# A change to a kernel

A Trainium2 kernel in Tile. Each change is traced through the code before it is run; then its result is given, and at the end why.

## The inputs

The reference program's inputs, by name, type and shape:

~~~text
L0_attn_x: float32 [16, 256, 256]
L0_attn_wq_codes: float32 [256, 2048]
L0_attn_wq_scales: float32 [8, 2048]
L0_attn_bq: float32 [2048]
L0_attn_wk_codes: float32 [256, 2048]
L0_attn_wk_scales: float32 [8, 2048]
L0_attn_bk: float32 [2048]
L0_attn_wv_codes: float32 [256, 2048]
L0_attn_wv_scales: float32 [8, 2048]
L0_attn_bv: float32 [2048]
L0_attn_wo_codes: float32 [2048, 256]
L0_attn_wo_scales: float32 [64, 256]
L0_attn_bo: float32 [256]
L0_ffn_gate_weight: float32 [64, 256]
L0_ffn_Wg: float32 [64, 176, 256]
L0_ffn_Wu: float32 [64, 176, 256]
L0_ffn_Wd: float32 [64, 256, 176]
L0_ffn_Sg: float32 [352, 256]
L0_ffn_Su: float32 [352, 256]
L0_ffn_Sd: float32 [256, 352]
~~~

## The kernel

This version passes the check below. Parts that the changes do not touch are left out, as marked.

~~~python
import math
from contextlib import ExitStack
import concourse.bass as bass
import concourse.tile as tile
from concourse import mybir
from concourse._compat import with_exitstack
from concourse.masks import make_identity, make_upper_triangular
F32 = mybir.dt.float32
F32R = mybir.dt.float32r
I32 = mybir.dt.int32
U32 = mybir.dt.uint32
AF = mybir.ActivationFunctionType
ALU = mybir.AluOpType
AX = mybir.AxisListType
PSUM = bass.MemoryType.PSUM
P = 128
B, S, D = 16, 256, 256
NH, HD = 16, 128
FEAT = NH * HD
T = B * S
NC = T // P
DC = D // P
QB = 32
HPG = 4
NPC = NH // HPG
E, M, CAP, K = 64, 176, 96, 6
NG, TG, GS = 8, 3, 8
MH = M // 2
MA, MC = 112, 64
MS = 352
EPS = 1e-5
SC = 1.0 / math.sqrt(HD)
FLOOR = -87.3
EG = 4
CG = 4
MS_CH = [(0, 128), (128, 128), (256, 96)]
RW = D + 16
ME, MW = D + 1, D + 1 + K
EWB = 7
NY = 3
EY = 44
SG0 = NC // CG // 2
LOW = 0xFFF
BARRIER = (2, 2, 0, 1, 2, 3, 2, 1)
MANT = 0x7FFFFF
@with_exitstack
def block_kernel(ctx, tc, x, wq, sq, wk, sk, wv, sv, wo, so, bqk, bv, bo, gateT, wg, wu, wd, sgT, suT, sdT, out):
# ... lines 48 to 50 left out
    dram = ctx.enter_context(tc.tile_pool(name="dram", bufs=1, space=bass.MemoryType.DRAM))
    h_d = dram.tile([T, D], F32, name="h_d")
    hT_d = dram.tile([P, NC // CG, DC, CG * P], F32, name="hT_d")
    ovT_d = dram.tile([E, T], F32, name="ovT_d")
    buf_d = dram.tile([E * CAP, RW], F32, name="buf_d")
    y_ds = [dram.tile([T, D], F32, name=f"y{i}_d") for i in range(NY)]
    def sum_rows(i, c0, c1):
        return y_ds[i].rearrange("(p c) d -> p c d", p=P)[:, c0:c1, :]
    keep = ctx.enter_context(tc.tile_pool(name="keep", bufs=1))
    lastt = keep.tile([P, E], F32, name="lastt")
    ident = keep.tile([P, P], F32, name="ident")
    eps_t = keep.tile([P, 1], F32, name="eps_t")
# ... lines 63 to 65 left out
    def behind_stored(ins, g):
        for s in stored[g].values():
            tc.add_manual_dep(
                ins.ins, s.ins.name,
                mybir.DependencyInfo(mybir.DependencyClass.Sync, mybir.DependencyReason.DATA), reason="residual in place",
            )
    def layer_stats(pool, src, n, tag, out):
        st = pool.tile([P, n, 6], F32, tag=f"{tag}st", name=f"{tag}st")
        mv = pool.tile([P, n, 2], F32, tag=f"{tag}mv", name=f"{tag}mv")
        for c in range(n):
            nc.vector.bn_stats(st[:, c, :], src[:, c, :])
            nc.vector.bn_aggr(mv[:, c, :], st[:, c, :])
            if c == 1 and n > 2:
                yield
        sd = pool.tile([P, n], F32, tag=f"{tag}sd", name=f"{tag}sd")
        rs = pool.tile([P, n], F32, tag=f"{tag}rs", name=f"{tag}rs")
# ... lines 82 to 85 left out
    def attention(split):
# ... lines 87 to 89 left out
        rc = ph0.enter_context(tc.tile_pool(name="rc" + nm_, bufs=1, side="right"))
        psm = ph0.enter_context(tc.tile_pool(name="psm" + nm_, bufs=2, side="right", space=PSUM, reuse_waits="tile"))
        rt = None
        xs = rc.tile([P, NC, D], F32, name="xs")
        wp = ph1.enter_context(tc.tile_pool(name="wp" + nm_, bufs=1))
        cp = ph1.enter_context(tc.tile_pool(name="cp" + nm_, bufs=1))
        at = ph1.enter_context(tc.tile_pool(name="at" + nm_, bufs=2))
        ps = ph1.enter_context(tc.tile_pool(name="ps" + nm_, bufs=2, space=PSUM))
        tri0 = rc.tile([P, P], F32, name="tri0")
        make_upper_triangular(nc, tri0, diag=False)
        tri = rc.tile([P, P], F32R, name="tri")
        nc.vector.tensor_copy(tri, tri0)
        ones = rc.tile([P, P], F32R, name="ones")
        nc.vector.tensor_scalar(ones, tri0, 0.0, 1.0, ALU.mult, ALU.add)
        iota = rc.tile([P, E], F32, name="iota")
        nc.gpsimd.iota(iota, [[1, E]], base=0, channel_multiplier=0, allow_small_or_imprecise_dtypes=True)
        base = rc.tile([P, E], F32, name="base")
# ... lines 107 to 109 left out
        tokid = rc.tile([P, NC], F32, name="tokid")
        nc.gpsimd.iota(tokid, [[P, NC]], base=0, channel_multiplier=1, allow_small_or_imprecise_dtypes=True)
        toki = rc.tile([P, NC], I32, name="toki")
        nc.gpsimd.iota(toki, [[1, NC]], base=0, channel_multiplier=NC)
        far = rc.tile([P, 1], F32, name="far")
        nc.gpsimd.iota(far, [[0, 1]], base=8192, channel_multiplier=8192, allow_small_or_imprecise_dtypes=True)
        nc.vector.memset(lastt, 0.0)
        run = rc.tile([P, E], F32, name="run")
        nc.vector.memset(run, 0.0)
        stage = ExitStack()
        wk2 = stage.enter_context(tc.tile_pool(name="wk2" + nm_, bufs=2, side="right"))
        NR = HPG * P // QB
        under = wk2.tile([NR, HPG * P], F32, tag="sb", name="under", bufs=2)
        nc.gpsimd.iota(under, [[1, HPG * P]], base=0, channel_multiplier=-QB, allow_small_or_imprecise_dtypes=True)
        sel = wk2.tile([NR, HPG, P], wt, name="sel", bufs=1)
        from0 = wk2.tile([NR, HPG * P], F32, tag="scale", name="from0", bufs=4)
# ... lines 126 to 129 left out
        zero = cp.tile([P, 256], F32, name="zero")
        empty = cp.tile([CAP, RW], F32, name="empty")
# ... lines 132 to 134 left out
        FW = HPG * HD
# ... lines 136 to 142 left out
        def piece_of(nm, j):
            codes, scales = views[nm]
            if nm == "wo":
                return codes[:, j * HPG : (j + 1) * HPG, :], scales[j * NR : (j + 1) * NR, :]
            return codes[:, :, j * FW : (j + 1) * FW], scales[:, j * FW : (j + 1) * FW]
        def fetch(nm, j):
            codes, scales = piece_of(nm, j)
            a, f = codes.shape[1] // 2, codes.shape[2]
            s = wk2.tile([NR, FW], F32, tag="scale", name=f"s{nm}{j}", bufs=4)[0 : scales.shape[0], 0:f]
            nc.sync.dma_start(s, scales)
            cs = []
            for i in range(2):
                c = wk2.tile([P, a, f], F32, tag="codes", name=f"c{nm}{j}_{i}", bufs=7)
                nc.sync.dma_start(c, codes[:, i * a : (i + 1) * a, :])
                cs.append(c.rearrange("p a f -> p (a f)"))
            fetched[nm, j] = cs, s
        def make_piece(nm, j, on_path):
            n, f = (HPG, D) if nm == "wo" else (DC, FW)
            ws[nm, j] = wp.tile([P, n, f], wt, tag=f"{nm}{j}", name=f"{nm}{j}")
# ... lines 162 to 164 left out
            if split:
                sr = wk2.tile([NR, FW], F32R, tag="sr", name=f"sr{nm}{j}", bufs=1)[0:r, 0:f]
                nc.scalar.copy(sr, s)
                s = sr
            for i in range(2):
                half = slice(i * FW, (i + 1) * FW)
                pb = psm.tile([P, FW], F32, tag="misc", name=f"sp{nm}{j}_{i}")
# ... lines 172 to 177 left out
                else:
                    sb = wk2.tile([P, FW], F32, tag="sb", name=f"sb{nm}{j}_{i}", bufs=2)
                    nc.scalar.copy(sb, pb)
                    nc.gpsimd.tensor_mul(w[:, half], cs[i], sb)
        with tc.manual_schedule(engines={mybir.EngineType.SP}):
# ... lines 183 to 186 left out
            bqk_t = cp.tile([P, NH, 2], F32, name="bqk_t")
            nc.scalar.dma_start(bqk_t, bqk)
            bv_t = cp.tile([P, NH], F32, name="bv_t")
# ... lines 190 to 198 left out
            bo_t = rc.tile([P, D], F32, name="bo_t")
            nc.sync.dma_start(bo_t, bo.partition_broadcast(P))
            gate_t = rc.tile([P, DC, E], F32, name="gate_t")
            last_in = nc.sync.dma_start(gate_t, gateT.rearrange("(c p) e -> p c e", p=P))
        if split:
            bits = cp.tile([P, FW], I32, name="bits")
            nc.vector.memset(bits, 0)
            sc_bits = cp.tile([P, 4, P], I32, name="sc_bits")
# ... lines 207 to 211 left out
        def parts_of(pool, shape, tag, name, bufs):
            if not split:
                return [pool.tile(shape, F32, tag=tag, name=name, bufs=bufs)]
            return [pool.tile(shape, F32R, tag=f"{tag}{i}", name=f"{name}_{i}", bufs=bufs) for i in range(2)]
        def clear_slots():
            with tc.issue_after(marks[-1].ins):
                nc.vector.memset(empty[:, 0:D], 0.0)
            slots = buf_d.rearrange("(g c j) d -> j c g d", c=CAP, j=EG)
            for j in range(EG):
                nc.sync.dma_start(slots[j], empty.unsqueeze(1).to_broadcast([CAP, E // EG, RW]))
        def clear_sums(i):
            with tc.issue_after(marks[-1].ins):
                nc.vector.memset(zero, 0.0)
            c0 = 0 if i else SG0 * CG
            nc.sync.dma_start(sum_rows(i, c0, NC), zero.unsqueeze(1).to_broadcast([P, NC - c0, D]))
        in_mv = cp.tile([P, NC, 2], F32, name="in_mv")
        in_rs = cp.tile([P, NC], F32, name="in_rs")
        in_done = [0]
        def in_stats(c0, n, finish=True):
            for c in range(c0, c0 + n):
                st = at.tile([P, 6], F32, tag="inst", name=f"inst{c}")
                nc.vector.bn_stats(st, xs[:, c, :])
                nc.vector.bn_aggr(in_mv[:, c, :], st)
            if finish:
                done = slice(in_done[0], c0 + n)
                in_done[0] = c0 + n
                nc.scalar.activation(in_rs[:, done], in_mv[:, done, 1], AF.Sqrt, bias=eps_t)
                nc.vector.reciprocal(in_rs[:, done], in_rs[:, done])
        xnT = {}
        def norm_in(b):
            xn = at.tile([P, 2, D], F32, tag="xn", name=f"xn{b}")
# ... lines 243 to 247 left out
            pt = psm.tile([P, DC, S], F32, tag="misc", name=f"xnp{b}")
# ... lines 249 to 256 left out
        def project_v(b, j, c):
            if c == 0:
                vs[b, j] = at.tile([P, 2, FW], F32, tag="v", name=f"v{b}_{j}", bufs=2)
            pv = psm.tile([P, FW], F32, tag="misc", name=f"pv{b}_{j}_{c}")
            terms = [(x, dc) for dc in range(DC) for x in xnT[b]]
            for i, (x, dc) in enumerate(terms):
                nc.tensor.matmul(
                    pv, lhsT=x[:, dc, c * P : (c + 1) * P], rhs=ws["wv", j][:, dc, :],
                    start=i == 0, stop=i == len(terms) - 1,
                )
            nc.scalar.copy(vs[b, j][:, c, :], pv)
        qks, pexp, pT, oT = {}, {}, {}, {}
        marks = []
        def project_qk(b, h):
            j, o = h // HPG, (h % HPG) * HD
            pq = ps.tile([P, 2, S], F32, tag="qk", name=f"pq{b}_{h}")
            for m, w in enumerate((ws["wq", j], ws["wk", j])):
                terms = [(x, dc) for dc in range(DC) for x in xnT[b]]
                for i, (x, dc) in enumerate(terms):
                    nc.tensor.matmul(
                        pq[:, m, :], lhsT=w[:, dc, o : o + HD], rhs=x[:, dc, :],
                        start=i == 0, stop=i == len(terms) - 1,
                    )
            qk = at.tile([P, 2, S], F32, tag="qk", name=f"qk{b}_{h}", bufs=3)
            marks[0:] = [nc.vector.tensor_tensor(qk, pq, bqk_t[:, h, :].unsqueeze(2).to_broadcast([P, 2, S]), ALU.add)]
            qks[b, h] = qk
        def scores(b, h):
            qk = qks.pop((b, h))
            sc = ps.tile([P, 2, S], F32, tag="sc", name=f"sc{b}_{h}")
            for c in range(2):
                nc.tensor.matmul(sc[:, c, :], lhsT=qk[:, 0, c * P : (c + 1) * P], rhs=qk[:, 1, :], start=True, stop=True)
            nm = at.tile([P, 2], F32, tag="nm", name=f"nm{b}_{h}")
            nc.vector.tensor_reduce(nm, sc, AX.X, ALU.max, negate=True)
            nms = at.tile([P, 2], F32, tag="nms", name=f"nms{b}_{h}")
            nc.vector.tensor_scalar_mul(nms, nm, SC)
            pe = at.tile([P, 2, S], F32, tag="pe", name=f"pe{b}_{h}", bufs=3)
            ssum = at.tile([P, 2], F32, tag="ssum", name=f"ssum{b}_{h}")
# ... lines 294 to 297 left out
            rs = at.tile([P, 2], F32, tag="rsum", name=f"rsum{b}_{h}")
# ... lines 299 to 302 left out
        def turn(b, h):
            pe = pexp.pop((b, h))
            pt = ps.tile([P, 2, S], F32, tag="pt", name=f"pt{b}_{h}", bufs=1)
            for kc in range(2):
                for c in range(2):
                    nc.tensor.transpose(pt[:, kc, c * P : (c + 1) * P], pe[:, c, kc * P : (kc + 1) * P], ident)
            pT[b, h] = at.tile([P, 2, S], F32, tag="pT", name=f"pT{b}_{h}")
            nc.scalar.copy(pT[b, h], pt)
        def weigh(b, h):
# ... lines 312 to 315 left out
            po = ps.tile([P, S], F32, tag="o", name=f"po{b}_{h}", bufs=1)
# ... lines 317 to 324 left out
        def project_out(b):
            g = b // 2
            if b % 2 == 0:
                att[g] = rt.tile([P, CG, D], F32, tag="att", name=f"att{g}", bufs=1)
            o = oT.pop(b)
            for c in range(2):
                pp = psm.tile([P, D], F32, tag="misc", name=f"pp{b}_{c}")
                terms = [(x, h) for h in range(NH) for x in o]
                for i, (x, h) in enumerate(terms):
                    nc.tensor.matmul(
                        pp, lhsT=x[:, h, c * P : (c + 1) * P], rhs=ws["wo", h // HPG][:, h % HPG, :],
                        start=i == 0, stop=i == len(terms) - 1,
                    )
                nc.vector.tensor_tensor(att[g][:, (b % 2) * 2 + c, :], pp, bo_t, ALU.add)
        def last_tokens():
            pl = psm.tile([E, P], F32, tag="misc", name="lastp")
            nc.tensor.transpose(pl, lastt, ident)
            lf = rt.tile([E, 1], F32, name="lf")
            nc.vector.tensor_reduce(lf, pl, AX.X, ALU.max)
            li = rt.tile([E, 1], I32, name="li")
            nc.vector.tensor_copy(li, lf)
            hl = rt.tile([E, D], F32, name="hl")
# ... lines 347 to 353 left out
        def put_last():
            ins = nc.gpsimd.dma_start(buf_d.rearrange("(g c j) d -> g c j d", c=CAP, j=EG)[:, CAP - 1, :, 0:D], hls[0])
            tc.declare_no_dep(ins.ins, group="scatter" + nm_, reason="the scatters fill no last slot")
            tc.add_to_no_dep_group("scatter" + nm_, ins.ins)
        def route(c0, n):
# ... lines 359 to 362 left out
            def halves():
                for c in range(0, n, 2):
                    yield range(c, c + 2)
            def tile_of(*shape, dt=F32, tag, bufs=1):
                t = rt.tile([P, CG * shape[0], *shape[1:]], dt, tag=tag, name=f"{tag}{c0}", bufs=bufs)
                return t[:, 0 : n * shape[0]]
            a = att[g][:, c1 : c1 + n, :]
            out = []
# ... lines 371 to 391 left out
            for cs in halves():
                for c in cs:
                    nc.vector.tensor_scalar(
                        h[:, c, 0:D], x1[:, c, :], mv[:, c, 0:1], rs[:, c : c + 1], ALU.subtract, ALU.mult
                    )
                if fine and cs[0] == 0:
                    yield
            nc.gpsimd.dma_start(h_d.rearrange("(c p) d -> p c d", p=P)[:, c0 : c0 + n, :], h[:, :, 0:D])
# ... lines 400 to 402 left out
            hT = rt.tile([P, DC, CG * P], F32, tag="hT", name=f"hT{c0}")[:, :, 0 : n * P]
            for dc in range(DC):
                pt = psm.tile([P, n * P], F32, tag="misc", name=f"hp{c0}_{dc}")
# ... lines 406 to 410 left out
            pl = psm.tile([P, n, E], F32, tag="misc", name=f"pl{c0}")
# ... lines 412 to 481 left out
            nc.vector.tensor_tensor(mk, mkf, oh4[:, :, 1, :], ALU.subtract)
            if not final:
                yield
            runs = rt.tile([P, CG + 1, E], F32R, tag="runs", name=f"runs{c0}")
            nc.vector.tensor_copy(runs[:, 0, :], run)
            for c in range(n):
# ... lines 488 to 490 left out
                )
                if fine and c == 1:
                    yield
            nc.vector.tensor_copy(run, runs[:, n, :].bitcast(F32))
            pp = psm.tile([P, n, E], F32, tag="misc", name=f"pos{c0}")
# ... lines 496 to 524 left out
            ov = tile_of(1, 8, tag="ov")
            nc.vector.tensor_scalar(ov, sv, 0.0, far, ALU.is_equal, ALU.mult)
            si = tile_of(1, 8, dt=I32, tag="si", bufs=2)
            nc.vector.scalar_tensor_tensor(si, ov, -1.0, sv, ALU.add, ALU.add)
            for c in range(n):
                for k in range(K):
                    ins = nc.gpsimd.indirect_dma_start(
                        out=buf_d[:, :],
                        out_offset=bass.IndirectOffsetOnAxis(ap=si[:, c, k : k + 1], axis=0),
                        in_=h[:, c, :], in_offset=None,
                        bounds_check=E * CAP - 1, oob_is_err=False,
                    )
                    tc.declare_no_dep(ins.ins, group="scatter" + nm_, reason="no two write one row within the bound")
                    tc.add_to_no_dep_group("scatter" + nm_, ins.ins)
            if final:
                put_last()
            yield
            wov = tile_of(1, E, tag="z")
            nc.vector.tensor_tensor(wov, mkf, low, ALU.subtract)
            nc.vector.tensor_tensor(ez, ez, zr.unsqueeze(2).to_broadcast([P, n, E]), ALU.mult)
            nc.vector.tensor_tensor(wov, wov, ez, ALU.mult)
            pt = psm.tile([E, n * P], F32, tag="misc", name=f"wovp{c0}")
            for c in range(n):
                nc.tensor.transpose(pt[:, c * P : (c + 1) * P], wov[:, c, :], ident)
            yield
            ovT = rt.tile([P, DC, CG * P], F32, tag="hT", name=f"ovT{c0}")[0:E, 0, 0 : n * P]
            nc.scalar.copy(ovT, pt)
            nc.scalar.dma_start(ovT_d[:, c0 * P : (c0 + n) * P], ovT)
        def check_codes(n):
            todo = [(nm, j, i) for nm in views for j in range(NPC) for i in range(2)]
            if chks:
                with tc.issue_after(marks[-1].ins):
                    nc.vector.tensor_tensor(bits, bits, chks.pop(), ALU.bitwise_or)
            if n < len(todo):
                nm, j, i = todo[n]
                codes = piece_of(nm, j)[0]
                a = codes.shape[1] // 2
                t = rt.tile([P, a, codes.shape[2]], F32, tag="chk", name=f"chk{nm}{j}_{i}")
                nc.sync.dma_start(t, codes[:, i * a : (i + 1) * a, :])
                chks.append(t.rearrange("p a f -> p (a f)").bitcast(I32))
        chks = []
        def find_bits():
            nc.vector.tensor_scalar(bits, bits, LOW, None, ALU.bitwise_and)
            nc.vector.tensor_scalar(sc_bits, sc_bits, MANT, None, ALU.bitwise_and)
            f2 = cp.tile([P, 2], F32, name="f2")
            nc.vector.tensor_reduce(f2[:, 0:1], bits, AX.X, ALU.max)
            nc.vector.tensor_reduce(f2[:, 1:2], sc_bits.rearrange("p a b -> p (a b)"), AX.X, ALU.max)
            f1 = cp.tile([P, 1], F32, name="f1")
            nc.vector.tensor_reduce(f1, f2, AX.X, ALU.max)
            pf = psm.tile([1, P], F32, tag="misc", name="pf")
            nc.tensor.transpose(pf, f1, ident)
            ff = cp.tile([1, 1], F32, name="ff")
            nc.vector.tensor_reduce(ff, pf, AX.X, ALU.max)
            flag = keep.tile([1, 1], I32, name="flag")
            nc.vector.tensor_scalar_min(flag, ff, 1.0)
            return flag
        flag = None
        in_stats(0, 2)
        norm_in(0)
        for nm in first:
            make_piece(nm, 0, True)
        for c in range(2):
            project_v(0, 0, c)
        steps = [(b, h) for b in range(B) for h in range(NH)]
        n = len(steps)
        routing = []
        for i in range(n + 4):
            if i < n:
                b, h = steps[i]
                if later and later[0][0] == i:
                    make_piece(*later.pop(0)[1:], False)
                    if not later:
                        stage.close()
                        rt = ph0.enter_context(
                            tc.tile_pool(name="rt" + nm_, bufs=1, side="right", reuse_waits="tile")
                        )
                if 2 <= i < 8 or 18 <= i < 10 + NC:
                    with tc.issue_after(marks[0].ins):
                        in_stats(i if i < 8 else i - 10, 1, i in (7, 9 + NC))
                if i == 20:
                    clear_slots()
                if i in (28, 40, 60):
                    clear_sums((28, 40, 60).index(i))
                if h == 10 and b + 1 < B:
                    norm_in(b + 1)
                project_qk(b, h)
            if 1 <= i <= n:
                scores(*steps[i - 1])
            if i < n and i % 2 == 0 and i + HPG < n:
                bb, hh = steps[i + HPG]
                project_v(bb, hh // HPG, (i % HPG) // 2)
            if 2 <= i <= n + 1:
                turn(*steps[i - 2])
            if i >= 4 and i % NH == 3:
                bb = i // NH - 1
                project_out(bb)
                if bb == B - 2:
                    routing.append(route(2 * bb, 2))
                elif bb % 2 == 1 and bb < B - 1:
                    routing.append(route(2 * bb - 2, CG))
            if 3 <= i <= n + 2:
                weigh(*steps[i - 3])
            if routing and next(routing[0], 0) == 0:
                routing.pop(0)
            if split and i >= 88 and i % 4 == 0:
                check_codes((i - 88) // 4)
            if split and i == 232:
                with tc.issue_after(marks[0].ins):
                    flag = find_bits()
        for r in routing:
            for _ in r:
                pass
        ph1.close()
        return flag, route(NC - 2, 2), ph0
    def ffn(nm_, last_route, ph0):
        EN = mybir.EngineType
        ph2, ph3, ph4, ph6 = ExitStack(), ExitStack(), ExitStack(), ExitStack()
        cp = ph2.enter_context(tc.tile_pool(name="cp2" + nm_, bufs=1, reuse_waits="tile"))
        ep = ph2.enter_context(tc.tile_pool(name="ep" + nm_, bufs=2, reuse_waits="tile"))
        ewp = ph3.enter_context(tc.tile_pool(name="ewp" + nm_, bufs=EWB - 1, reuse_waits="tile"))
        ps = ph2.enter_context(tc.tile_pool(name="ps2" + nm_, bufs=2, space=PSUM, reuse_waits="tile"))
        eids = cp.tile([CAP, E], F32, name="eids")
        nc.gpsimd.iota(eids, [[1, E]], base=0, channel_multiplier=0, allow_small_or_imprecise_dtypes=True)
        last = cp.tile([CAP, 1], F32, name="last")
        nc.gpsimd.iota(last, [[0, 1]], base=0, channel_multiplier=1, allow_small_or_imprecise_dtypes=True)
        nc.vector.tensor_scalar(last, last, float(CAP - 1), None, ALU.is_equal)
        ol = cp.tile([P, D], F32, name="ol")
        sg_t = cp.tile([P, DC, MS], F32, name="sg_t")
        nc.sync.dma_start(sg_t, sgT.rearrange("(c p) m -> p c m", p=P))
        su_t = cp.tile([P, DC, MS], F32, name="su_t")
        nc.sync.dma_start(su_t, suT.rearrange("(c p) m -> p c m", p=P))
        sd_t = cp.tile([P, len(MS_CH), D], F32, name="sd_t")
        for i, (m0, m) in enumerate(MS_CH):
            nc.sync.dma_start(sd_t[0:m, i, :], sdT[m0 : m0 + m, :])
        hTs, aTs, gus = {}, {}, {}
        def load_h(g):
            hTs[g] = ep.tile([P, DC, CG * P], F32, tag="hT", name=f"hs{g}")
            nc.scalar.dma_start(hTs[g], hT_d[:, g])
        def shared_in(g, i, ws=(0, 1)):
            m0, m = MS_CH[i]
            for w in ws:
                w = (sg_t, su_t)[w]
                pg = ps.tile([P, CG * P], F32, tag="a", name=f"sp{g}_{i}", bufs=4)
                for dc in range(DC):
                    nc.tensor.matmul(
                        pg[0:m, :], lhsT=w[:, dc, m0 : m0 + m], rhs=hTs[g][:, dc, :], start=dc == 0, stop=dc == DC - 1
                    )
                gus.setdefault((g, i), []).append(pg)
        def shared_act(g, i):
            m = MS_CH[i][1]
            if i == 0:
                aTs[g] = ep.tile([P, len(MS_CH), CG * P], F32, tag="aT", name=f"aT{g}")
            pg, pu = gus.pop((g, i))
            sg = ep.tile([P, CG * P], F32, tag="ssg", name=f"ssg{g}_{i}")
            nc.scalar.activation(sg[0:m, :], pg[0:m, :], AF.Silu)
            nc.vector.tensor_mul(aTs[g][0:m, i, :], sg[0:m, :], pu[0:m, :])
        def shared_out(po, g, c, start, stop):
            for i, (m0, m) in enumerate(MS_CH):
                nc.tensor.matmul(
                    po, lhsT=aTs[g][0:m, i, c * P : (c + 1) * P], rhs=sd_t[0:m, i, :],
                    start=start and i == 0, stop=stop and i == len(MS_CH) - 1,
                )
        ss = {}
        def shared_put(g, c):
            if c == 0:
                ss[g] = ep.tile([P, CG, D], F32, tag="ssg2", name=f"s{g}", bufs=1)
            s = ss[g]
            po = ps.tile([P, 2, D], F32, tag="o", name=f"so{g}_{c}")
            for i in range(2):
                shared_out(po[:, i, :], g, c + i, True, True)
            nc.scalar.copy(s[:, c : c + 2, :], po)
            if c and g < SG0:
                nc.scalar.dma_start(sum_rows(0, g * CG, (g + 1) * CG), s)
        NG_ = E // EG
        wts, bns, bTs, cws, wcs, toks, acts, obs = {}, {}, {}, {}, {}, {}, {}, {}
        tiles = [0]
        def group_tile(name):
            tiles[0] += 1
            pool = ewp if tiles[0] % EWB else ewp2
            return pool.tile([P, EG * (2 * DC * M + D) + EG // 2 * D], F32, tag="w", name=name)
        def load_group(g, qs=range(EG // 2)):
            if g not in wts:
                t = group_tile(f"w{g}")
                n = 2 * EG * DC * M
                wts[g] = (
                    t[:, 0:n].rearrange("p (w e c m) -> p w e c m", w=2, e=EG, c=DC),
                    t[0:MA, n : n + EG * D].rearrange("p (e d) -> p e d", e=EG),
                    t[:, n + EG * D :].rearrange("p (q d) -> p q d", q=EG // 2),
                )
            w, wa, wc = wts[g]
            j0, j1 = EG // 2 * min(qs), EG // 2 * (max(qs) + 1)
            e0, e1 = g * EG + j0, g * EG + j1
            for i, v in enumerate((wg, wu)):
                nc.sync.dma_start(w[:, i, j0:j1], v[:, e0:e1])
            nc.sync.dma_start(wa[0:MH, j0:j1], wd[:, e0:e1, 0, :])
            nc.sync.dma_start(wa[MH:MA, j0:j1], wd[0 : MA - MH, e0:e1, 1, :])
            for i in range(2):
                nc.sync.dma_start(
                    wc[i * MC : (i + 1) * MC, min(qs) : max(qs) + 1],
                    wd[MA - MH : MH, e0:e1, 1, :].rearrange("p (q i) d -> p i q d", i=2)[:, i],
                )
        def shared_steps():
            late = []
            for g in range(SG0):
                for i in range(len(MS_CH)):
                    shared_in(g, i, (0,))
                    yield
                    shared_in(g, i, (1,))
                    for f in late:
                        f()
                    late = [lambda g=g, i=i: shared_act(g, i)]
                    if i == 0 and 1 <= g < SG0 - 1:
                        load_h(g + 1)
                    yield
                    if i == 1 and g >= 1:
                        for c in range(0, CG, 2):
                            shared_put(g - 1, c)
                            yield
            shared_act(SG0 - 1, len(MS_CH) - 1)
            yield
            for c in range(0, CG, 2):
                shared_put(SG0 - 1, c)
        with tc.manual_schedule(engines={EN.PE, EN.DVE, EN.Activation, EN.SP}):
            load_h(0)
            load_h(1)
            for g in range(EWB - 1):
                load_group(g)
            sh = shared_steps()
            for fill in BARRIER:
                for _ in range(fill):
                    next(sh)
                next(last_route, None)
            for _ in last_route:
                next(sh, None)
            for _ in sh:
                pass
        ph0.close()
        ewp2 = ph3.enter_context(tc.tile_pool(name="ewp2" + nm_, bufs=1, reuse_waits="tile"))
        xp = ph4.enter_context(tc.tile_pool(name="xp" + nm_, bufs=2, side="right", reuse_waits="tile"))
        pst = ph6.enter_context(tc.tile_pool(name="pst" + nm_, bufs=2, side="right", space=PSUM, reuse_waits="tile"))
        def load_buf(g, q):
            bns[g] = xp.tile([CAP, EG, RW], F32, tag="bn", name=f"bn{g}", bufs=5)
            q.dma_start(bns[g], buf_d.rearrange("(g c j) d -> g c j d", j=EG, c=CAP)[g])
        def slot_weights(g):
            bn = bns[g]
            eq = xp.tile([CAP, EG, K], F32, tag="eq", name=f"eq{g}")
            nc.vector.tensor_tensor(
                eq, bn[:, :, ME : ME + K],
                eids[:, g * EG : (g + 1) * EG].unsqueeze(2).to_broadcast([CAP, EG, K]), ALU.is_equal,
            )
            nc.vector.tensor_tensor(eq, eq, bn[:, :, MW : MW + K], ALU.mult)
            wcs[g] = xp.tile([CAP, EG], F32, tag="wc", name=f"wc{g}")
            nc.vector.tensor_reduce(wcs[g], eq, AX.X, ALU.add)
            nc.vector.tensor_scalar_add(wcs[g], wcs[g], last[:, 0:1])
            toks[g] = xp.tile([CAP, EG], I32, tag="tok", name=f"tok{g}", bufs=5)
            nc.vector.tensor_copy(toks[g], bn[:, :, D].bitcast(I32))
        def rows_turn(e):
            bn, j = bns[e // EG], e % EG
            pt = pst.tile([P, DC, CAP], F32, tag="t", name=f"bp{e}")
            for dc in range(DC):
                nc.tensor.transpose(pt[:, dc, :], bn[:, j, dc * P : (dc + 1) * P], ident[0:CAP, 0:CAP])
            bTs[e] = xp.tile([P, DC, CAP], F32, tag="bT", name=f"bT{e}", bufs=3)
            nc.vector.tensor_copy(bTs[e], pt)
        def join_rest(e):
            cws[e] = xp.tile([P, DC, 2 * MC], F32, tag="cw", name=f"cw{e}", bufs=4)
            nc.vector.tensor_copy(
                cws[e].rearrange("p c (w m) -> p w c m", w=2), wts[e // EG][0][:, :, e % EG, :, MA:M]
            )
        def expert_in(e):
            g, j = e // EG, e % EG
            bT, w, cw = bTs.pop(e), wts[g][0], cws.pop(e)
            pg = ps.tile([P, 3, CAP], F32, tag="a", name=f"pg{e}", bufs=4)
            for out, ls in (
                (pg[0:MA, 0, :], [w[:, 0, j, dc, 0:MA] for dc in range(DC)]),
                (pg[:, 2, :], [cw[:, dc, :] for dc in range(DC)]),
                (pg[0:MA, 1, :], [w[:, 1, j, dc, 0:MA] for dc in range(DC)]),
            ):
                for dc in range(DC):
                    nc.tensor.matmul(out, lhsT=ls[dc], rhs=bT[:, dc, :], start=dc == 0, stop=dc == DC - 1)
            half = slice(e % 2 * MC, (e % 2 + 1) * MC)
            sg = xp.tile([P, 2, CAP], F32, tag="sg", name=f"sg{e}")
            nc.scalar.activation(sg[0:MA, 0, :], pg[0:MA, 0, :], AF.Silu)
            nc.scalar.activation(sg[half, 1, :], pg[0:MC, 2, :], AF.Silu)
            return sg, pg, half
        def expert_mul(e, sg, pg, half):
            acts[e] = xp.tile([P, 2, CAP], F32, tag="act", name=f"act{e}", bufs=4)
            nc.vector.tensor_mul(acts[e][half, 1, :], sg[half, 1, :], pg[MC:P, 2, :])
            nc.vector.tensor_mul(acts[e][0:MA, 0, :], sg[0:MA, 0, :], pg[0:MA, 1, :])
        def experts_out(q):
            es = (2 * q, 2 * q + 1)
            g = es[0] // EG
            if es[0] % EG == 0:
                obs[g] = xp.tile([CAP, EG, D], F32, tag="ob", name=f"ob{g}", bufs=3)
            a = [acts.pop(e) for e in es]
            po = [ps.tile([CAP, D], F32, tag="o", name=f"eo{e}") for e in es]
            for i, e in enumerate(es):
                nc.tensor.matmul(po[i], lhsT=a[i][0:MA, 0, :], rhs=wts[g][1][:, e % EG, :], start=True, stop=False)
            for i in range(2):
                half = slice(i * MC, (i + 1) * MC)
                nc.tensor.matmul(
                    po[i], lhsT=a[i][half, 1, :], rhs=wts[g][2][half, q % (EG // 2), :], start=False, stop=True
                )
            for i, e in enumerate(es):
                j = e % EG
                nc.scalar.mul(obs[g][:, j, :], po[i], wcs[g][:, j : j + 1])
                nc.gpsimd.indirect_dma_start(
                    out=y_ds[e % (NY if e < EY else 2)][:, :],
                    out_offset=bass.IndirectOffsetOnAxis(ap=toks[g][:, j : j + 1], axis=0),
                    in_=obs[g][:, j, :], in_offset=None,
                    bounds_check=T - 1, oob_is_err=False, compute_op=ALU.add,
                )
            if es[1] % EG == EG - 1:
                nc.scalar.dma_start(ol[g * EG : (g + 1) * EG, :], obs[g][CAP - 1 : CAP, :, :])
        G = SG0 + 1
        ends = [0, G, 1, 2, G + 1, 3, SG0, G + 2]
        pieces = {0: (G + 1, 1), 1: (G + 1, 2), 2: (G + 2, 0), 3: (G + 2, 1), 4: (G + 2, 2)}
        direct = (1, 3, 5)
        ys, ovTs, stat = {}, {}, {}
        Y, V = CG * D, CG * P
        H = V // 2
        def place(t, at, g, i):
            ys.setdefault(g, {})[i] = t[:, at : at + Y].rearrange("p (c d) -> p c d", d=D)
        def load_sum(g, i):
            nc.sync.dma_start(ys[g][i], sum_rows(i, g * CG, (g + 1) * CG))
        def load_ov(t, at, g):
            ovTs[g] = t[:, at : at + H]
            for i in range(2):
                nc.sync.dma_start(ovTs[g][i * E : (i + 1) * E], ovT_d[:, g * V + i * H : g * V + (i + 1) * H])
        def load_early(k):
            t = group_tile(f"y{k}")
            for n in range(4):
                if k < 2:
                    place(t, n * Y, ends[4 * k + n], 2)
                    load_sum(ends[4 * k + n], 2)
                else:
                    place(t, n * Y, ends[2 * (k - 2) + n // 2], n % 2)
            load_ov(t, 4 * Y, ends[k])
        with tc.manual_schedule():
            for g in range(5):
                load_buf(g, nc.gpsimd)
            load_group(EWB - 1)
            join_rest(0)
            join_rest(1)
            rows_turn(0)
            rows_turn(1)
            slot_weights(0)
            load_h(SG0)
            load_h(G)
            for q in range(E // 2 + 1):
                todo = []
                for e in (2 * q, 2 * q + 1):
                    if e + 2 < E:
                        rows_turn(e + 2)
                    if e < E:
                        todo.append((e, *expert_in(e)))
                        if len(todo) == 1:
                            expert_mul(*todo[0])
                if q in (12, 16, 20):
                    shared_in(SG0, (q - 12) // 4)
                if q == E // 2:
                    shared_in(G, 0)
                if q >= 1:
                    experts_out(q - 1)
                if q < E // 2:
                    expert_mul(*todo[1])
                if q + 1 < E // 2:
                    join_rest(2 * q + 2)
                    join_rest(2 * q + 3)
                if q in (13, 17, 21):
                    shared_act(SG0, (q - 13) // 4)
                    if q == 21:
                        load_h(G + 1)
                if q in (23, 27):
                    shared_put(SG0, (q - 23) // 2)
                g, k = divmod(q, EG // 2)
                if k == 1 and g + 1 < NG_:
                    slot_weights(g + 1)
                if g >= 1:
                    if k == 0 and g + 4 < NG_:
                        load_buf(g + 4, nc.scalar)
                    if g + EWB - 1 < NG_:
                        load_group(g + EWB - 1, (k,))
                    elif k == 0 and g + EWB - 1 - NG_ < 6:
                        load_early(g + EWB - 1 - NG_)
            ph6.close()
            ph5, ph7 = ExitStack(), ExitStack()
            yp = ph5.enter_context(tc.tile_pool(name="yp" + nm_, bufs=2, reuse_waits="tile"))
            pso = ph7.enter_context(tc.tile_pool(name="pso" + nm_, bufs=2, side="right", space=PSUM, reuse_waits="tile"))
            def put_out(n):
                g = ends[n]
                po = [p_.tile([P, 2, D], F32, tag="o", name=f"ov{g}_{i}") for i, p_ in enumerate((ps, pso))]
                for i in range(2):
                    if g > SG0:
                        for c in range(2):
                            shared_out(po[c][:, i, :], g, 2 * c + i, True, False)
                    for c in range(2):
                        rows = slice(c * E, (c + 1) * E)
                        nc.tensor.matmul(
                            po[c][:, i, :], lhsT=ovTs[g][rows, i * P : (i + 1) * P], rhs=ol[rows], start=g <= SG0, stop=True
                        )
                def add(c):
                    y = ys[g][0 if n in direct else 2][:, 2 * c : 2 * c + 2, :]
                    return lambda: nc.vector.tensor_tensor(y, y, po[c], ALU.add)
                return [add(c) for c in range(2)]
            def sum_y(n):
                y = ys[ends[n]]
                nc.gpsimd.tensor_add(y[0], y[0], y[1])
                if n in direct:
                    nc.gpsimd.tensor_add(y[0], y[0], y[2])
            def take_stats(n, c, m):
                g = ends[n]
                y = ys[g][0][:, c : c + m, :]
                if n not in direct:
                    nc.vector.tensor_add(y, y, ys[g][2][:, c : c + m, :])
                st = yp.tile([P, m, 6], F32, tag=f"st{m}", name=f"st{g}_{c}")
                mv = yp.tile([P, m, 2], F32, tag=f"mv{m}", name=f"mv{g}_{c}")
                for i in range(m):
                    nc.vector.bn_stats(st[:, i, :], y[:, i, :])
                    nc.vector.bn_aggr(mv[:, i, :], st[:, i, :])
                stat[g, c] = mv
            def take_root(n, c, m):
                g = ends[n]
                rs = yp.tile([P, m], F32, tag=f"rs{m}", name=f"rs{g}_{c}")
                nc.scalar.activation(rs, stat[g, c][:, :, 1], AF.Sqrt, bias=eps_t)
                stat[g, c] = rs, stat[g, c]
            def factors(n, c, m, eng):
                g = ends[n]
                rs, mv = stat.pop((g, c))
                nc.vector.reciprocal(rs, rs)
                nb = yp.tile([P, m], F32, tag=f"nb{m}", name=f"nb{g}_{c}")
                nc.vector.tensor_scalar(nb, rs, -1.0, None, ALU.mult)
                eng.tensor_tensor(nb, nb, mv[:, :, 0], ALU.mult)
                return rs, nb
            def scale(y, c, m, rs, nb):
                for i in range(m):
                    nc.scalar.activation(
                        y[:, c + i, :], y[:, c + i, :], AF.Identity, bias=nb[:, i : i + 1], scale=rs[:, i : i + 1]
                    )
            nt, last = len(ends), ends[-1]
            t = xp.tile([P, EG * RW], F32, tag="bn", name="yv", bufs=5)
            for i, g in enumerate(ends[6:]):
                load_ov(t, i * H, g)
            nc.sync.dma_start(ol[E:P], ol[0:E])
            nc.gpsimd.tensor_add(ys[SG0][2], ys[SG0][2], ss[SG0])
            for g in ends:
                for i in range(2):
                    load_sum(g, i)
            t = xp.tile([P, EG * RW], F32, tag="bn", name="xl", bufs=5)
            xl = t[:, 0:Y].rearrange("p (c d) -> p c d", d=D)
            behind_stored(nc.sync.dma_start(xl, out_v[:, last * CG : (last + 1) * CG, :]), last)
            shared_in(G, 1)
            shared_act(G, 0)
            shared_in(G, 2)
            shared_act(G, 1)
            load_h(G + 2)
            shared_in(G + 1, 0)
            shared_act(G, 2)
            sum_y(0)
            act = (G + 1, 0)
            for n, g in enumerate(ends):
                add = put_out(n)
                if n in pieces:
                    shared_in(*pieces[n])
                if n:
                    scale(ys[ends[n - 1]][0], 0, CG, *factors(n - 1, 0, CG, nc.gpsimd))
                if n + 1 < nt:
                    sum_y(n + 1)
                if n:
                    h = ends[n - 1]
                    behind_stored(
                        nc.gpsimd.dma_start(out_v[:, h * CG : (h + 1) * CG, :], ys[h][0], accum_op=ALU.add), h
                    )
                if n + 1 == nt:
                    break
                for f in add:
                    f()
                take_stats(n, 0, CG)
                if act:
                    shared_act(*act)
                act = pieces.get(n)
                if n == max(pieces):
                    shared_act(*act)
                    act = None
                take_root(n, 0, CG)
            y = ys[last][0]
            outs = (nc.sync, nc.scalar)
            for f, c in zip(add, (0, 2)):
                f()
                take_stats(n, c, 2)
                take_root(n, c, 2)
                rs, nb = factors(n, c, 2, nc.vector)
                if c == 0:
                    scale(y, 0, 2, rs, nb)
                    nc.gpsimd.tensor_add(y[:, 0:2, :], y[:, 0:2, :], xl[:, 0:2, :])
                    nc.sync.dma_start(out_v[:, last * CG : last * CG + 2, :], y[:, 0:2, :])
                    continue
                scale(y, 2, 1, rs, nb)
                nc.vector.tensor_scalar(y[:, 3, :], y[:, 3, :], rs[:, 1:2], nb[:, 1:2], ALU.mult, ALU.add)
                for i in (3, 2):
                    nc.vector.tensor_add(y[:, i, :], y[:, i, :], xl[:, i, :])
                    outs[i % 2].dma_start(out_v[:, last * CG + i, :], y[:, i, :])
            ph7.close()
            ph5.close()
            ph4.close()
            ph3.close()
            ph2.close()
    flag, r, ph0 = attention(True)
    ffn("a", r, ph0)
    more = nc.values_load(flag[0:1, 0:1], min_val=0, max_val=1)
    with tc.If(more != 0):
        _, r, ph0 = attention(False)
        ffn("b", r, ph0)
def kernel(**inputs):
    import numpy as np
    import concourse.bacc as bacc
    from concourse.bass_utils import run_bass_kernel_spmd
    a = {k: np.asarray(v) for k, v in inputs.items()}
    A, F = "L0_attn_", "L0_ffn_"
    def experts_in(w):
        return w.reshape(E, M, DC, P).transpose(3, 0, 2, 1)
    arrays = {
        "x": a[A + "x"].reshape(T, D),
        "wq": a[A + "wq_codes"], "sq": a[A + "wq_scales"],
        "wk": a[A + "wk_codes"], "sk": a[A + "wk_scales"],
        "wv": a[A + "wv_codes"], "sv": a[A + "wv_scales"],
        "wo": a[A + "wo_codes"], "so": a[A + "wo_scales"],
        "bqk": np.stack([a[A + "bq"].reshape(NH, HD).T, a[A + "bk"].reshape(NH, HD).T], axis=2),
        "bv": a[A + "bv"].reshape(NH, HD).T,
        "bo": a[A + "bo"],
        "gateT": a[F + "gate_weight"].T,
        "wg": experts_in(a[F + "Wg"]),
        "wu": experts_in(a[F + "Wu"]),
        "wd": a[F + "Wd"].reshape(E, D, 2, MH).transpose(3, 0, 2, 1),
# ... lines 1058 to 1061 left out
    args = [
        nc.dram_tensor(k, v.shape, mybir.dt.from_np(v.dtype), kind="ExternalInput").ap() for k, v in arrays.items()
    ]
    args.append(nc.dram_tensor("out", (T, D), F32, kind="ExternalOutput").ap())
    with tile.TileContext(nc) as tc:
        block_kernel(tc, *args)
    r = run_bass_kernel_spmd(nc, [arrays], core_ids=[0])
    return r.results[0]["out"].reshape(B, S, D)
~~~

## The check

Each version is built for the chip and then run in the instruction-level simulator with its race detector on. The run must end, and the outputs must be finite and agree with the reference within bounds. A version can fail by a data race, a semaphore race, a deadlock, NaN or inf, wrong values, a read of memory that it has not written, or a refusal by the build. The simulator fills memory that was never written with NaN and refuses most reads of bytes that still belong to an earlier tile. Tile gives a tile its slot at its first write; tiles of one tag take their slots in the order in which the code first writes them, while other ready work may be reordered; a deadlock over slots is found when the kernel is built.

## Change 1, to the kernel above

~~~diff
--- before.py
+++ after.py
@@ -672,7 +672,7 @@
                 gus.setdefault((g, i), []).append(pg)
         def shared_act(g, i):
             m = MS_CH[i][1]
-            if i == 0:
+            if i == 0 and g not in aTs:
                 aTs[g] = ep.tile([P, len(MS_CH), CG * P], F32, tag="aT", name=f"aT{g}")
             pg, pu = gus.pop((g, i))
             sg = ep.tile([P, CG * P], F32, tag="ssg", name=f"ssg{g}_{i}")
@@ -836,7 +836,7 @@
             if es[1] % EG == EG - 1:
                 nc.scalar.dma_start(ol[g * EG : (g + 1) * EG, :], obs[g][CAP - 1 : CAP, :, :])
         G = SG0 + 1
-        ends = [0, G, 1, 2, G + 1, 3, SG0, G + 2]
+        ends = [0, 1, 2, 3, SG0, G, G + 1, G + 2]
         pieces = {0: (G + 1, 1), 1: (G + 1, 2), 2: (G + 2, 0), 3: (G + 2, 1), 4: (G + 2, 2)}
         direct = (1, 3, 5)
         ys, ovTs, stat = {}, {}, {}
@@ -852,6 +852,9 @@
                 nc.sync.dma_start(ovTs[g][i * E : (i + 1) * E], ovT_d[:, g * V + i * H : g * V + (i + 1) * H])
         def load_early(k):
             t = group_tile(f"y{k}")
+            if k == 6:
+                aTs[G + 2] = t[:, 0 : len(MS_CH) * V].rearrange("p (i s) -> p i s", s=V)
+                return
             for n in range(4):
                 if k < 2:
                     place(t, n * Y, ends[4 * k + n], 2)
@@ -904,7 +907,7 @@
                         load_buf(g + 4, nc.scalar)
                     if g + EWB - 1 < NG_:
                         load_group(g + EWB - 1, (k,))
-                    elif k == 0 and g + EWB - 1 - NG_ < 6:
+                    elif k == 1:
                         load_early(g + EWB - 1 - NG_)
             ph6.close()
             ph5, ph7 = ExitStack(), ExitStack()
~~~

### Trace

1. The diff, hunk by hunk.
- `shared_act`: the tile of tag `aT` (pool `ep`, `bufs=2`) is taken at `i == 0` only if `g not in aTs`.
- `ends` becomes `[0, 1, 2, 3, 4, 5, 6, 7]` (SG0 = 4, G = 5). It was `[0, 5, 1, 2, 6, 3, 4, 7]`. It indexes `ys`, `ovTs`, `ss`, `aTs` and the `direct` and `pieces` positions.
- `load_early`: at `k == 6` a slice of a weight-sized tile becomes `aTs[7]`, followed by a return.
- Loop condition: `load_early` runs at `k == 1`, and the bound `< 6` is gone.

2. Which calls does the new condition make? NG_ = 16 and EWB - 1 = 6, so groups load while g + 6 < 16, that is up to g = 9. `for q in range(E // 2 + 1)` gives q = 0..32, and `divmod(q, 2)` gives (g, k).
- First trip: q = 21 gives (10, 1) and `load_early(0)`.
- Middle: q = 25 gives (12, 1) and `load_early(2)`.
- Last: q = 31 gives (15, 1) and `load_early(5)`.
- q = 32 gives (16, 0), where `k == 1` is false.

The argument 6 would need q = 33. The branch `if k == 6` therefore never runs, and `aTs[7]` is not placed in a weight slot.

3. Weight slots under the later calls. Groups 0..15 are tiles 1..16, and y0..y5 are tiles 17..22. Tile 17 follows tile 10, group 9, whose experts 36..39 end with `experts_out(19)` at q = 20, before q = 21. Tile 22 follows tile 15, group 14, whose experts 56..59 end with `experts_out(29)` at q = 30, before q = 31. All waits point backwards.

4. Could `load_sum(.., 2)` at q = 21 miss a scatter? Sum 2 receives experts with e % 3 == 2 below 44, the last being e = 41. That one is written by `experts_out(20)`, called at q = 21 ahead of `load_early(0)`. The load at q = 23 is later still. The move places these reads behind every writer of sum 2.

5. Are all `ys` and `ovTs` entries made? Calls 0 and 1 place part 2 for `ends[0..3]` and `ends[4..7]`. Calls 2..5 place parts 0 and 1 for two groups each, which covers eight. `load_ov` covers `ends[0..5]`, and the `yv` tile covers groups 6 and 7. `ys[SG0][2]` exists before the shared sum is added. No name is missing.

6. The `aT` tag. With the dead branch, `g not in aTs` is true at every `i == 0`, so eight tiles use two slots: aT0 A, aT1 B, aT2 A, aT3 B, aT4 A, aT5 B, aT6 A, aT7 B.
- aT6 needs aT4 released. `shared_put(SG0, ...)` reads aT4 at q = 23 and 27, and `put_out` reads `aTs` only for `g > SG0`. It is free.
- aT7 needs aT5 released. aT5 is read by `shared_out` inside `put_out(n)` where `ends[n] == 5`, now n = 5 (formerly n = 1).

7. When is aT7 first written? Following `act`:
- n = 0: `shared_act(6, 0)`.
- n = 1: `(6, 1)`.
- n = 2: `shared_in(7, 0)` is issued, `(6, 2)` consumed.
- n = 3: `shared_act(7, 0)`, whose `nc.vector.tensor_mul(aTs[g][0:m, i, :], ...)` is the first write of aT7.

This write waits for the matmuls of `put_out(5)`, two trips later.

8. Can TensorE reach `put_out(5)` while that multiply waits? The region is `with tc.manual_schedule():`, which keeps each queue in written order. At n = 4, `shared_in(7, 2)` takes two tiles of tag `a` (`bufs=4`). The four slots then belong to (7, 0) and (7, 1). The pair of (7, 0) is released only after the stalled `tensor_mul` has read `pu`. TensorE therefore stops at n = 4, ahead of `put_out(5)`.

The circle is: the VectorE multiply waits for matmuls at n = 5, these stand behind `shared_in(7, 2)`, and that waits for the multiply. `tc.manual_schedule()` holds both TensorE and VectorE to the written order, so neither engine steps around the block.

9. Could aT5 be released earlier? Its release depends on all its accessors, the reads at n = 5 included. The old order put group 5 at n = 1, before n = 3. The new one does not. None of the omitted lines touches this tag or loop.

10. Weighing. Loads, sums and weight slots are consistent. The order of `ends` stretches the life of aT5 past the first write of aT7, and the branch that would give aT7 other space is unreachable. This cycle is certain on every schedule and is due when slots are assigned during the build, before any value is computed. The forecast is a deadlock.

Verdict before the run: it deadlocks (chance of passing: 4 in 100).

### Result

The version deadlocked.

~~~text
DeadlockException: Deadlock detected!
Tile aT7_17175 (needed by I-17178, InstTensorTensor from kernel.py::680) is waiting for a slot of tag 'aT' of pool 'epa' (bufs=2); all of that tag's slots are held by aT5_17003, aT6_17055.
Tile sp7_2_17190 (needed by I-17191, InstMatmult from kernel.py::669) is waiting for a slot of tag 'a' of pool 'ps2a' (bufs=4); all of that tag's slots are held by sp7_0_17109, sp7_1_17147, sp7_1_17150, sp7_2_17187.
If the tiles on a line above must be live at the same time, raise bufs= for their tag or give some of them another tag.
  line 1069, in kernel: with tile.TileContext(nc) as tc:
~~~

## Trying a fix

Step 8 found this circle and step 2 its root. In the message, aT7 lacks an `aT` slot (held by aT5 and aT6) and sp7_2 lacks an `a` slot. `elif k == 1:` never passes 6; the repair must make that call after group 15's last matmuls, at q = 32.

~~~diff
--- before.py
+++ after.py
@@ -908,5 +908,5 @@
                     if g + EWB - 1 < NG_:
                         load_group(g + EWB - 1, (k,))
-                    elif k == 1:
+                    elif k == 1 or q == E // 2:
                         load_early(g + EWB - 1 - NG_)
             ph6.close()
~~~

At q = 32, g is 16, so the argument is 6 and `aTs[G + 2]` becomes a slice of tile 23. That tile follows tile 16, group 15, whose last reads are in `experts_out(31)`, before the first write at n = 3. The slice needs 1536 of 4352 columns. Tag `aT` then serves only aT0 to aT6, and aT6 takes aT4's slot. The early calls keep their places behind the writers of sum 2. A hidden fault of the new order of `ends` remains the main risk, a small one. Chance of passing: 89 in 100.

The patched version passed the check.

The run confirms that one added call, `load_early(6)` at q = 32, clears both waits and that values agree within bounds; the patched version was not run on a chip. The patch cures the fault and gives up no part of the change: the new `ends` and the `k == 1` calls stay. The try says that the call must come after group 15's last matmuls, at q = 32, which is too strict: the slot is given at the first write, at n = 3, and that write waits for those matmuls wherever the call stands. A call right after `load_early(5)` at q = 31, or right after the q loop, would be another place. No hunk was tested alone.

## Why change 1 failed

The rule is that a tile gets its slot at its first write, and a slot passes on only after the last use of the tile that held it. In the kernel before the change, group 5 stood at n = 1 in `ends`, ahead of the first write of aT7 at n = 3, so two slots of `aT` sufficed. `tc.manual_schedule()` keeps the written order.

On a chip. The build stops while the instructions are being ordered, so no program exists and nothing reaches a chip.

The trace in hindsight. The forecast was right, and the cause was reached. Steps 2, 7 and 8 decided it. Step 8 has a false sentence: "The pair of (7, 0) is released only after the stalled `tensor_mul` has read `pu`". Only the `pu` tile hangs on the multiply. The `pg` tile is read by the Silu alone, and the message lists one sp7_0 and one sp7_2 among the four holders. The stop therefore falls on the second sp7_2, and the circle stands either way. Step 1 also lists `ss` among what `ends` indexes; the printed code of the tail reads it only as `ss[SG0]`, which does not bear on the verdict. The patched version ran with the order of `ends` and the moved loads of steps 3 and 4 in place, and the check found no fault in them.

To carry over. When a change reorders consumers and moves one tile to other space through a conditional call, run the loop to its last trip to see that the call is made. Then compare each tile's last use with the first write that reuses its slot, in the written order of the queues.
